# A change to a kernel

A Trainium2 kernel in raw Bass. Each change is traced through the code before it is run; then its result is given, and at the end why.

## The inputs

From the reference program:

~~~python
kernel_name = 'mk_adaln_attn_ffn_d1_seqx_r4_7b1700'
~~~

The reference program's inputs, by name, type and shape:

~~~text
x: float32 [64, 64, 256]
itok_B_0_2: int32 [64]
L0_cond_Wi0: float32 [5, 256, 1024]
L0_cond_Wi1: float32 [5, 256, 1024]
L0_cond_Wo: float32 [5, 1024, 256]
L0_cond_sWi0: float32 [256, 1024]
L0_cond_sWi1: float32 [256, 1024]
L0_cond_sWo: float32 [1024, 256]
L0_cond_g0: float32 [512, 256]
L0_cond_g1: float32 [256, 2]
L0_attn_Wq: float32 [256, 256]
L0_attn_bq: float32 [256]
L0_attn_Wk: float32 [256, 256]
L0_attn_bk: float32 [256]
L0_attn_Wv: float32 [256, 256]
L0_attn_bv: float32 [256]
L0_attn_Wo: float32 [256, 256]
L0_attn_bo: float32 [256]
L0_cond2_expert_wi: float32 [4, 256, 1024]
L0_cond2_expert_wo: float32 [4, 1024, 256]
L0_cond2_share_wi: float32 [3, 256, 1024]
L0_cond2_share_wo: float32 [3, 1024, 256]
L0_cond2_gate_vecs: float32 [3, 4]
L0_cond2_gate_w1: float32 [1024, 256]
L0_cond2_gate_w2: float32 [256, 4]
L0_ffn_rW1: float32 [256, 1024]
L0_ffn_rb1: float32 [1024]
L0_ffn_rW2: float32 [1024, 1024]
L0_ffn_rb2: float32 [1024]
L0_ffn_rW3: float32 [1024, 8]
L0_ffn_rb3: float32 [8]
L0_ffn_eW1: float32 [8, 256, 1024]
L0_ffn_eb1: float32 [8, 1024]
L0_ffn_eW2: float32 [8, 1024, 256]
L0_ffn_eb2: float32 [8, 256]
~~~

## The kernel

This version passes the check below. Parts that the changes do not touch are left out, as marked.

~~~python
import numpy as np
import concourse.bass as bass
from concourse import mybir
from contextlib import ExitStack
F32, F16, BF16, I32, U32 = (mybir.dt.float32, mybir.dt.float16, mybir.dt.bfloat16,
                            mybir.dt.int32, mybir.dt.uint32)
ALU = mybir.AluOpType
ACT = mybir.ActivationFunctionType
AX = mybir.AxisListType
ds = bass.ds
B, S, D, F = 64, 64, 256, 1024
NT = B * S
KC, FC = D // 128, F // 128
H, HD = 16, 16
TYPES, E2 = 3, 4
NE, CAP = 8, int(S / 8 * 1.25)
GB = 4
CH = GB * S
NCH = (B + TYPES * (GB - 1)) // GB
NTP = NT + CH
# ... lines 21 to 24 left out
NA = B // GB
# ... lines 26 to 28 left out
SX, SW = 4.0, 64.0
SH = SX * SW
SO = SH * SW
SY, SA = 16.0, 16.0
SQ = SY * SA
SZ = 8.0
# ... lines 35 to 40 stand in the diff
E_EXP = 3
ATTN_W = 0
# ... lines 43 to 48 left out
def build(nc, a):
    ctx = ExitStack()
    with ctx:
# ... lines 52 to 58 left out
        xh = sb("xh", [128, 2, KC, NTP], F16)
        wstage = sb("wstage", [128, 2, MAT], F32)
        misc = sb("misc", [128, 6656], F32)
        row = sb("row", [128, 128], F32)
        pidx = sb("pidx", [128, 1], F32)
        ident = sb("ident", [128, 128], F32)
# ... lines 65 to 69 left out
        head_mask = sb("head_mask", [128, 8], F32)
# ... lines 71 to 73 left out
        small = sb("small", [128, 232], F32)
        gate_in = sb("gate_in", [128, 4, KC, B + GB], F32)
        gates = sb("gates", [128, B, 4], F32)
        bias = sb("bias", [128, 8 + 16 + 64], F32)
# ... lines 78 to 81 left out
        ps = ctx.enter_context(nc.psum_tensor("ps", [128, 8, 512], F32))
        def region(slot, nbytes, dt, at=0):
# ... lines 84 to 87 left out
        at = [0]
        def attn_buf(nbytes, dt):
            v = region(ATTN_WORK, nbytes, dt, at[0])
            at[0] += nbytes
            assert at[0] <= 8 * SLOT * 2
            return v
        ex = attn_buf(2048, F32).rearrange("p (k n) -> p k n", k=KC)
        sh = attn_buf(2048, F32).rearrange("p (k n) -> p k n", k=KC)
        xin = attn_buf(2048, F32).rearrange("p (k n) -> p k n", k=KC)
        x1 = attn_buf(2048, F32).rearrange("p (k n) -> p k n", k=KC)
# ... lines 98 to 104 stand in the diff
        oh_ = attn_buf(2048, F16).rearrange("p (h k n) -> p h k n", h=2, k=KC)
        def vp(r, j):
            return ps[:, 6 + r, :].rearrange("p (g c) -> p g c", c=2 * HD)[:, :, j * HD:(j + 1) * HD]
        def vb(part, r, j):
# ... lines 109 to 111 left out
        sm = small[:, 32:64].rearrange("p (r n) -> p r n", r=2)
        rs = small[:, 64:96].rearrange("p (r n) -> p r n", r=2)
        h1 = region(H1_SLOT, 16384, F16).rearrange("p (f h n) -> p f h n", f=FC, h=2)
        h2 = region(H2_SLOT, 16384, F16).rearrange("p (f h n) -> p f h n", f=FC, h=2)
        zsrc = region(ZSRC_SLOT, 8192, F32).rearrange("p (j k n) -> p j k n", j=4, k=KC)
# ... lines 117 to 138 left out
        ebf = misc[:, 1024:2048].bitcast(F16).rearrange("p (u b h n) -> p u b h n", u=2, b=2, h=2)
        x1f = misc[:, 2560:3072].rearrange("p (u k n) -> p u k n", u=2, k=KC)
        yo = misc[:, 3072:3584].rearrange("p (u b k n) -> p u b k n", u=2, b=2, k=KC)
        ab = bias[:, 0:8].rearrange("p (w k) -> p w k", w=4)
        rb1, rb2 = bias[:, 8:16], bias[:, 16:24]
        eb1 = bias[:, 24:88]
        rb3 = small[:, 96:104]
        eb1_now = small[:, 104:112]
        itok_i, itok_f, rank = small[0:B, 192:193].bitcast(I32), small[0:B, 193:194], small[0:B, 194:195]
        gate_vec, type_oh, cnt = small[:, 196:208], small[0:B, 208:211], small[:, 212:215]
        starts, nchunks = small[:, 216:219], small[:, 220:223]
        gsum, tmp3 = small[:, 224:227], small[:, 228:231]
# ... lines 151 to 159 left out
        T_START, T_OFFC, T_OFFE, T_POS, T_PERM = 0, 20, 40, 64, 84
        cshare_d = scratch("cshare_d", [128, KC, NTP], F32)
        cexp_d = scratch("cexp_d", [128, KC, NTP], F32)
        x1_d = scratch("x1_d", [128, KC, NT], F32)
        src_d = [scratch(f"src{j}_d", [128, KC, NTP], F32) for j in range(4)]
        eout_d = scratch("eout_d", [NE * PER_E, 2 * D], F16)
        s = {n: sem(n) for n in (
            "iotas", "dve", "small_in", "bias_in", "type_oh", "order_mm", "batch_oh", "perm_mm", "pexp",
# ... lines 168 to 174 stand in the diff
            "w3_in", "w3",
            "oh", "pos_mm", "ssub", "sexp", "slot_oh", "zt_mm", "zt", "dp_mm", "xe_hi", "xe_lo", "ct_mm", "ct",
            "eb1", "eb2_in", "eb2", "m_mm", "m_t", "m_hi", "m_lo", "m_out", "ev", "eo_hi", "eo_lo", "eo_st0", "eo_st1", "eo_st2", "eo_st3",
            "fin_in0", "fin_in1", "fin_mm", "fin", "fin_st0", "fin_st1")}
        class FfnPass:
            def __init__(self, name, iters, n, gated, dynamic, two_experts, slots, need_w, out_d, feat):
# ... lines 181 to 184 left out
                self.l1, self.hi, self.h, self.l2, self.ev, self.feat_done, self.st = (
                    sem(f"{name}_{x}") for x in ("l1", "hi", "hidden", "l2", "evac", "feat", "store"))
# ... lines 187 to 201 left out
        ce = FfnPass("ce", NCH // 2, CH, True, True, False, C_EXP, 12, cexp_d, 0)
        es = [FfnPass(f"s{j}", B // 16, 512, False, False, False, E_SHARE[j], 14 + (0, 3, 5)[j], src_d[1 + j], 1 + j)
# ... lines 204 to 206 left out
        def before(p):
            return {"ce": cs, "s1": es[0], "s2": es[1], "ee": es[2]}.get(p.name)
        def w16(slot, part, col, width=128):
# ... lines 210 to 215 stand in the diff
            nc.gpsimd.iota(row[:, :], [[1, 128]], base=0, channel_multiplier=0,
                           allow_small_or_imprecise_dtypes=True).then_inc(s["iotas"], 1)
            nc.gpsimd.iota(pidx[:, :], [[1, 1]], base=0, channel_multiplier=1,
                           allow_small_or_imprecise_dtypes=True).then_inc(s["iotas"], 1)
            loads = [(a["c_swi0"], 0, SW, None), (a["c_swi1"], 1, SW, None), (a["c_swo"], 2, SW, None)]
# ... lines 221 to 232 left out
            loads += [(a["m_w1"][0], MOE_W[0][0], SW, (es[2].l2, 2 * es[2].iters)), (a["m_w2"][0], MOE_W[0][1], SW, None)]
            for e in range(1, NE):
                wait = (s["slot_oh"], 1) if e == 1 else (s["m_out"], 2 * (e - 1))
# ... lines 236 to 243 stand in the diff
                        pool.wait_ge(s["w_ready"], i)
                    fetch(i + 1)
                if wait is not None:
                    pool.wait_ge(*wait)
                st = wstage[:, i % 2, :]
                hi, lo = (arena[:, slot * SLOT + h * MAT:slot * SLOT + (h + 1) * MAT] for h in (0, 1))
                nc.gpsimd.tensor_scalar(st, st, scale, None, ALU.mult).then_inc(s["wchain"], 1)
                pool.wait_ge(s["wchain"], 2 * i + 1)
# ... lines 252 to 257 stand in the diff
            sp.dma_start(gate_vec, a["gv"].partition_broadcast(128)).then_inc(s["small_in"], 16)
            sp.dma_start(bias[:, :], a["bias"]).then_inc(s["bias_in"], 16)
# ... lines 260 to 264 left out
            def x_group(g, u, fresh=False):
# ... lines 266 to 268 left out
                for j in range(8):
                    load_x(xf[:, u, :, j * S:(j + 1) * S], g * 16 + (8 * u + j)).then_inc(s[f"x_in{u}"], 16)
            def stores(p):
                def store(i, half, n):
# ... lines 273 to 278 left out
                    sp.dma_start(p.out_d[:, :, ds(first, p.n)], outb[:, :, 0:p.n]).then_inc(p.st, 16)
# ... lines 280 to 306 left out
            def exsh(c):
                sp.dma_start(ex, cexp_d[:, :, ds(c * CH, CH)]).then_inc(s["exsh_in"], 16)
                sp.dma_start(sh, cshare_d[:, :, ds(c * CH, CH)]).then_inc(s["exsh_in"], 16)
# ... lines 310 to 325 stand in the diff
            sp.dma_start(misc[:, 4608:6656], a["e_g1"]).then_inc(s["gw_in"], 16)
            sp.dma_start(misc[:, 1024:1032], a["e_g2"]).then_inc(s["gw_in"], 16)
            sp.dma_start(misc[:, 2560:2624], a["r_w3"]).then_inc(s["w3_in"], 16)
            def z_load(k):
                for j in range(4):
                    sp.dma_start(zsrc[:, j, :, :], src_d[j][:, :, ds(k * CH, CH)]).then_inc(s["z_in"], 16)
# ... lines 332 to 344 left out
            with sp.Fori(0, NP // 2) as half_t:
                t = half_t * 2
                for u in range(2):
                    sp.wait_ge(s["fin"], t + (u + 1))
                    sp.wait_ge(s["tables"], 1)
                    for b2 in range(2):
                        b = sp.value_load(tbl[0:1, ds(t * 2 + (2 * u + b2 + T_PERM), 1)], min_val=0, max_val=B - 1)
                        sp.dma_start(a["out"][ds(b, 1)].rearrange("b p (k n) -> p (b k) n", k=KC),
                                     yo[:, u, b2, :, :]).then_inc(s[f"fin_st{u}"], 16)
# ... lines 354 to 356 left out
        def _(pe):
            mm = nc.tensor.matmul
            pe.wait_ge(s["type_oh"], 1)
            mm(ps[:, 0, 0:TYPES], ones[0:B, :], type_oh, start=True, stop=True)
            mm(ps[0:B, 1, 0:TYPES], upper[0:B, 0:B], type_oh, start=True, stop=True).then_inc(s["order_mm"], 1)
            pe.wait_ge(s["batch_oh"], 1)
            mm(ps[0:1, 2, 0:B], pidx[0:B, 0:1], batch_oh, start=True, stop=True).then_inc(s["perm_mm"], 1)
            def ffn(p):
                pe.wait_ge(s["w_ready"], p.need_w)
                if p is cs:
                    pe.wait_ge(s["tables"], 1)
# ... lines 368 to 374 stand in the diff
                def at_chunk(i, half):
                    if not p.dynamic:
                        return 0, (i * 2 + half) * 512
# ... lines 378 to 382 left out
                def weight(off, half, matrix, part, col):
# ... lines 384 to 386 left out
                    return arena[:, ds(off + base, 128)]
                def first(i, st, place):
                    half, f = divmod(st, FC)
# ... lines 390 to 395 stand in the diff
                            for n, (wp, xp) in enumerate(SPLIT):
                                last = mm(ps[:, bank, col:col + p.n], weight(off, half, g, wp, k * F + f * 128),
                                          xh[:, xp, k, ds(start, p.n)],
                                          start=(k == 0 and n == 0), stop=(k == KC - 1 and n == 2))
                    last.then_inc(p.l1, 1)
                def second(i, st, place):
# ... lines 402 to 407 stand in the diff
                            last = mm(ps[:, 4 + 2 * half + m, 0:p.n],
                                      weight(place[0], half, 2 if p.gated else 1, wp, f * D + m * 128),
                                      hid[:, st % 4, hp, 0:p.n], start=(f == 0 and n == 0),
                                      stop=(f == FC - 1 and n == 2))
                    if f == FC - 1:
                        last.then_inc(p.l2, 1)
# ... lines 414 to 450 left out
            def wide_products(dst, w, m, data):
                for k in range(KC):
                    for j, (wp, xp) in enumerate(SPLIT):
                        last = mm(dst, w16(ATTN_W, wp, (w * KC + k) * D + m * 128), data(xp, k),
                                  start=(k == 0 and j == 0), stop=(k == KC - 1 and j == 2))
# ... lines 456 to 494 stand in the diff
                                last = mm(ps[:, 6 + b // 2, (b % 2) * D:(b % 2 + 1) * D],
                                          yd[:, yp, k, b, :, :].rearrange("p r n -> p (r n)"),
                                          w16(ATTN_W, wp, (2 * KC + k) * D, D),
# ... lines 498 to 521 stand in the diff
            with pe.Fori(2, NA) as c:
                attn(c, True, True)
            attn(NA, False, True)
# ... lines 525 to 608 left out
            def expert_in(e, par, st):
                half, f = divmod(st, FC)
# ... lines 611 to 619 left out
            def expert_out(e, par, st):
                half, f = divmod(st, FC)
# ... lines 622 to 668 left out
        def _(act):
            fn = nc.scalar.activation
# ... lines 671 to 678 left out
            def ffn(p):
                def hidden(i, st):
                    act.wait_ge(p.l1, i * 16 + (st + 1))
                    bank, col = p.bank(st, 0)
# ... lines 683 to 688 left out
                def evacuate(i, half):
# ... lines 690 to 692 left out
                    if p.two_experts:
                        if half == 0:
# ... lines 695 to 697 left out
                            fn(outb[:, :, 0:p.n], ps[:, 4:6, 0:p.n], ACT.Copy,
                               scale=wab[:, 0, ds(i, 1)]).then_inc(p.ev, 1)
                        return
                    if not (isinstance(i, int) and i == 0 and half == 0):
                        act.wait_ge(p.st, i * 32 + 16 * half)
                    fn(outb[:, :, 0:p.n], ps[:, 4 + 2 * half:6 + 2 * half, 0:p.n], ACT.Copy,
                       scale=1 / SO).then_inc(p.ev, 1)
# ... lines 705 to 718 left out
            def gate(turn):
                act.wait_ge(s["gsub"], turn)
                fn(gates[:, :, 0:2 * turn], gates[:, :, 0:2 * turn], ACT.Exp).then_inc(s["gexp"], 1)
            ffn(cs)
            ffn(ce)
            gate(1)
            def y_parts(c):
# ... lines 726 to 754 stand in the diff
                    last.then_inc(s["o_hi"], 1)
                if new:
                    act.wait_ge(s["v_mm"], c + 1)
                    for r in range(2):
                        for j in range(2):
# ... lines 760 to 777 stand in the diff
            gate(2)
            def z_parts(k):
                act.wait_ge(s["z_sum"], k + 1)
                act.wait_ge(ee.l2, 2 * ee.iters)
                fn(xh[:, 0, :, ds(k * CH, CH)], zsrc[:, 0, :, :], ACT.Copy, scale=SZ).then_inc(s["z_hi"], 1)
            def rhidden(c, st, fresh):
                act.wait_ge(s["r_mm"], c * 16 + (st + 1))
                if st < FC:
                    src, dst, b_, scale = ps[:, st % 4, :], h1[:, st, 0, :], rb1[:, st:st + 1], 1.0
                else:
                    fo = st - FC
                    src, dst, b_, scale = ps[:, 4 + fo % 2, :], h2[:, fo, 0, :], rb2[:, fo:fo + 1], 1 / SW
# ... lines 790 to 792 left out
                fn(dst, src, ACT.Relu, bias=b_, scale=scale).then_inc(s["r_hi"], 1)
# ... lines 794 to 819 left out
            def ehidden(e, st):
                half, f = divmod(st, FC)
# ... lines 822 to 867 left out
        def _(dve):
            v = nc.vector
            links = [0]
            def link(ins):
                ins.then_inc(s["dve"], 1)
                links[0] += 1
                dve.wait_ge(s["dve"], links[0])
# ... lines 875 to 898 left out
            p0, p1, start, typ, t_ = (scr[:, 96 + 20 * j:116 + 20 * j] for j in range(5))
# ... lines 900 to 917 left out
            def x_group(g, u):
                dve.wait_ge(s["x_hi"], g + 1)
                v.scalar_tensor_tensor(xh[:, 1, :, ds(g * 512, 512)], xf[:, u, :, :], SX, xh[:, 0, :, ds(g * 512, 512)],
                                       ALU.mult, ALU.subtract).then_inc(s["x_lo"], 1)
# ... lines 922 to 942 left out
            link(v.scalar_tensor_tensor(gsum[:, 0:1], half_mask[:, 1:2], -64.0, pidx[:, 0:1], ALU.mult, ALU.add))
            link(v.tensor_scalar(scr[:, 0:64], row[:, 0:64], gsum[:, 0:1], MASKED, ALU.is_gt, ALU.mult))
            v.tensor_copy(causal[:, :, :], scr[:, 0:64].unsqueeze(1).to_broadcast([128, 8, S]))
            link(v.tensor_scalar(t_[:, 0:8], row[:, 0:8], float(HD), pidx[:, 0:1], ALU.mult, ALU.subtract))
            v.tensor_scalar(typ[:, 0:8], t_[:, 0:8], -float(HD), None, ALU.is_gt)
            link(v.tensor_scalar(t_[:, 0:8], t_[:, 0:8], 0.0, None, ALU.is_le))
            v.tensor_tensor(head_mask[:, :], t_[:, 0:8], typ[:, 0:8], ALU.mult)
            dve.wait_ge(s["bias_in"], 32)
            v.tensor_scalar(bias[:, 0:6], bias[:, 0:6], SQ, None, ALU.mult)
            v.tensor_scalar(bias[:, 8:88], bias[:, 8:88], SR, None, ALU.mult).then_inc(s["consts"], 1)
            def ffn(p):
                def hidden(i, st):
                    bank, col = p.bank(st, 1 if p.gated else 0)
                    src, n = ps[:, bank, col:col + p.n], i * 16 + (st + 1)
                    if p.gated:
# ... lines 958 to 960 left out
                        v.tensor_tensor(hid[:, st % 4, 1, 0:p.n], p.fbuf(st), hid[:, st % 4, 0, 0:p.n],
                                        ALU.subtract).then_inc(p.h, 1)
                    else:
                        dve.wait_ge(p.hi, n)
                        v.scalar_tensor_tensor(hid[:, st % 4, 1, 0:p.n], src, 0.0, hid[:, st % 4, 0, 0:p.n],
                                               ALU.max, ALU.subtract).then_inc(p.h, 1)
                def evacuate(i, half):
                    if p.two_experts:
                        if half == 0:
                            return
                        dve.wait_ge(p.l2, i * 2 + 2)
                        dve.wait_ge(p.ev, i * 2 + 1)
                        v.scalar_tensor_tensor(outb[:, :, 0:p.n], ps[:, 6:8, 0:p.n], wab[:, 1, ds(i, 1)],
                                               outb[:, :, 0:p.n], ALU.mult, ALU.add).then_inc(p.ev, 1)
                        dve.wait_ge(p.ev, i * 2 + 2)
                    else:
                        dve.wait_ge(p.ev, i * 2 + (half + 1))
                    nb = p.n // S
                    if p.dynamic:
                        c = i if p.two_experts else i * 2 + half
                        b0 = dve.value_load(tbl[0:1, ds(c + T_POS, 1)], min_val=0, max_val=B)
                    else:
                        b0 = (i * 2 + half) * nb
# ... lines 984 to 998 left out
            def gate(n_out, turn):
# ... lines 1000 to 1011 left out
                v.tensor_tensor(g, logits, over_j, ALU.subtract).then_inc(s["gsub"], 1)
# ... lines 1013 to 1015 left out
                link(v.tensor_tensor(g, g, over_j, ALU.mult))
                dve.sem_inc(s["gates"], 1)
# ... lines 1018 to 1042 stand in the diff
                v.reduce_max(mx[:, r, :], sc, AX.X).then_inc(s["mx"], 1)
# ... lines 1044 to 1087 stand in the diff
                        last = v.scalar_tensor_tensor(oh_[:, 1, m, :], ps[:, 4, m * CH:(m + 1) * CH], ab[:, 2, m:m + 1],
                                                      oh_[:, 0, m, :], ALU.add, ALU.subtract)
                    last.then_inc(s["o_lo"], 1)
                if new:
                    dve.wait_ge(s["v_hi"], c + 1)
                    for r in range(2):
                        for j in range(2):
# ... lines 1095 to 1120 stand in the diff
            gate(4, 2)
            dve.wait_ge(s["w3_in"], 16)
            raw = misc[:, 2560:2624].rearrange("p (f e) -> p f e", f=FC)
            link(v.tensor_scalar(w3[:, 0, :, :], raw, SW, None, ALU.mult))
            v.scalar_tensor_tensor(w3[:, 1, :, :], raw, SW, w3[:, 0, :, :], ALU.mult, ALU.subtract).then_inc(s["w3"], 1)
# ... lines 1126 to 1132 stand in the diff
                                zsrc[:, 0:2, :, :].rearrange("p j k n -> p j (k n)"),
                                zsrc[:, 2:4, :, :].rearrange("p j k n -> p j (k n)"), ALU.add).then_inc(s["zchain"], 1)
                dve.wait_ge(s["zchain"], k * 2 + 2)
                v.tensor_tensor(zsrc[:, 0, :, :], zsrc[:, 0, :, :], zsrc[:, 1, :, :], ALU.add).then_inc(s["z_sum"], 1)
                dve.wait_ge(s["z_hi"], k + 1)
                cols = ds(k * CH, CH)
                v.scalar_tensor_tensor(xh[:, 1, :, cols], zsrc[:, 0, :, :], SZ, xh[:, 0, :, cols],
                                       ALU.mult, ALU.subtract).then_inc(s["z_lo"], 1)
            def logits(c):
                dve.wait_ge(s["l_mm"], c + 1)
                v.scalar_tensor_tensor(logit[:, ds(c * 4, 4), :], ps[:, 6, 0:4 * NE].rearrange("p (t e) -> p t e", t=4),
                                       1 / (SR * SW), rb3.unsqueeze(1).to_broadcast([128, 4, NE]),
                                       ALU.mult, ALU.add).then_inc(s["logit"], 1)
            def router(c, previous, more):
                for st in range(16):
                    dve.wait_ge(s["r_hi"], c * 16 + (st + 1))
                    dst = h1[:, st, :, :] if st < FC else h2[:, st - FC, :, :]
                    v.tensor_tensor(dst[:, 1, :], gt[:, (st % 2) * 512:(st % 2 + 1) * 512], dst[:, 0, :],
                                    ALU.subtract).then_inc(s["r_lo"], 1)
# ... lines 1152 to 1254 left out
def kernel(**inputs):
# ... lines 1256 to 1258 left out
    def rows(w):
        *lead, r, n = w.shape
        return np.ascontiguousarray(np.moveaxis(w.reshape(*lead, r // 128, 128, n), -2, -3)).reshape(*lead, 128, -1)
    def cols(b):
# ... lines 1263 to 1291 left out
~~~

## The check

Each version is built for the chip and then run in the instruction-level simulator with its race detector on. The run must end, and the outputs must be finite and agree with the reference within bounds. A version can fail by a data race, a semaphore race, a deadlock, NaN or inf, wrong values, a read of memory that it has not written, or a refusal by the build. The simulator fills memory that was never written with NaN and refuses most reads of bytes that still belong to an earlier tile.

## Change 1, to the kernel above

~~~diff
--- before.py
+++ after.py
@@ -35,6 +35,7 @@
 SR = SZ * SW
 SEO, SCW = 64.0, 16.0
 MASKED = -1e30
+KBD_DVE = 5
 C_SHARE = (0, 1, 2)
 C_EXP = 3
 E_SHARE = ((12, 13), (1, 2), (11, 14))
@@ -98,7 +99,7 @@
         yd = attn_buf(4096, F16).rearrange("p (h k b r n) -> p h k b r n", h=2, k=KC, b=GB, r=2)
         qh = attn_buf(2048, F16).rearrange("p (h k n) -> p h k n", h=2, k=KC)
         kh = attn_buf(2048, F16).rearrange("p (h k n) -> p h k n", h=2, k=KC)
-        kbd = attn_buf(16384, F16).rearrange("p (h m b n) -> p h m b n", h=2, m=KC, b=GB)
+        kbd = attn_buf(16384, F16).rearrange("p (h m b e n) -> p h m b e n", h=2, m=KC, b=GB, e=8)
         vbd = attn_buf(4096, F16).rearrange("p (h b c) -> p h b c", h=2, b=GB)
         prob = attn_buf(8192, F32).rearrange("p (r n) -> p r n", r=2)
         pt = attn_buf(8192, F16).rearrange("p (r h n) -> p r h n", r=2, h=2)
@@ -168,7 +169,7 @@
             "tables", "consts",
             "w_in", "wchain", "w_ready", "x_in0", "x_in1", "x_hi", "x_lo",
             "gw_in", "grep", "ghid_mm", "ghid", "glog_mm", "gsub", "gexp", "gates",
-            "exsh_in", "y_mul", "y_sum", "y_hi", "y_lo", "y_dup", "qk_mm", "qk_hi", "qk_lo", "kbd", "s_mm",
+            "exsh_in", "y_mul", "y_sum", "y_hi", "y_lo", "qk_mm", "qk_hi", "qk_lo", "kbd", "kbd_act", "s_mm",
             "mx", "sub", "exp", "norm", "p_ready", "t_mm", "pt_hi", "pt_lo", "pv_mm", "o_hi", "o_lo",
             "v_mm", "v_hi", "v_lo", "wo_mm", "xin_in", "xb", "x1", "x1_hi", "x1_lo", "x1_out",
             "z_in", "zchain", "z_sum", "z_hi", "z_lo", "r_mm", "r_t", "r_hi", "r_lo", "l_mm", "logit",
@@ -210,6 +211,16 @@
             lo = slot * SLOT + part * MAT + col
             return arena[:, lo:lo + width]
         SPLIT = ((0, 0), (0, 1), (1, 0))
+        y_twice = ex.rearrange("p k (b n) -> p (k b) n", b=GB).unsqueeze(2).to_broadcast([128, KC * GB, 2, S])
+        def kbd_head(h):
+            return kbd.rearrange("p h m b e n -> p (h m b) e n")[:, :, h, :]
+        kh_batches = kh.rearrange("p h k (b n) -> p (h k b) n", b=GB)
+        def heads(x):
+            return x.rearrange("p (h n) -> p h n", h=H)
+        def weighted(engine, buf, b0, nb, j):
+            b4 = buf.rearrange("p k (b n) -> p k b n", b=nb)
+            g = gates[:, ds(b0, nb), j:j + 1].rearrange("p b j -> p (b j)").unsqueeze(1).unsqueeze(3)
+            return engine.tensor_tensor(b4, b4, g.to_broadcast([128, KC, nb, S]), ALU.mult)
         block = ctx.enter_context(nc.Block())
         @block.gpsimd
         def _(pool):
@@ -236,8 +247,8 @@
                 loads += [(a["m_w1"][e], MOE_W[e % 2][0], SW, wait), (a["m_w2"][e], MOE_W[e % 2][1], SW, None)]
             def fetch(i):
                 pool.dma_start(wstage[:, i % 2, :], loads[i][0]).then_inc(s["w_in"], 16)
-            fetch(0)
-            for i, (_, slot, scale, wait) in enumerate(loads):
+            def cut_up(i):
+                _, slot, scale, wait = loads[i]
                 pool.wait_ge(s["w_in"], 16 * (i + 1))
                 if i + 1 < len(loads):
                     if i >= 1:
@@ -252,6 +263,32 @@
                 nc.gpsimd.tensor_copy(hi, st).then_inc(s["wchain"], 1)
                 pool.wait_ge(s["wchain"], 2 * i + 2)
                 nc.gpsimd.tensor_tensor(lo, st, hi, ALU.subtract).then_inc(s["w_ready"], 1)
+            fetch(0)
+            for i in range(17):
+                cut_up(i)
+            def y_make(c):
+                pool.wait_ge(s["exsh_in"], c * 32 + 32)
+                weighted(nc.gpsimd, ex, c * GB, GB, 0)
+                weighted(nc.gpsimd, sh, c * GB, GB, 1).then_inc(s["y_mul"], 1)
+                pool.wait_ge(s["y_mul"], c + 1)
+                nc.gpsimd.tensor_tensor(ex, ex, sh, ALU.add).then_inc(s["y_sum"], 1)
+            def normalise(c, r):
+                pool.wait_ge(s["norm"], c * 4 + (2 * r - 2))
+                p_ = heads(prob[:, r, :])
+                nc.gpsimd.tensor_tensor(p_, p_, rs[:, r, :].unsqueeze(2).to_broadcast([128, H, S]),
+                                        ALU.mult).then_inc(s["p_ready"], 1)
+            pool.wait_ge(s["gates"], 1)
+            y_make(0)
+            y_make(1)
+            with pool.Fori(1, NA - 1) as c:
+                y_make(c + 1)
+                normalise(c, 0)
+                normalise(c, 1)
+            for c in (NA - 1, NA):
+                normalise(c, 0)
+                normalise(c, 1)
+            for i in range(17, len(loads)):
+                cut_up(i)
         @block.sync
         def _(sp):
             sp.dma_start(itok_i, a["itok"]).then_inc(s["small_in"], 16)
@@ -310,16 +347,23 @@
             def xin_load(c):
                 for j in range(GB):
                     load_x(xin[:, :, j * S:(j + 1) * S], c * GB + j).then_inc(s["xin_in"], 16)
+            def x1_store(c):
+                sp.wait_ge(s["x1_lo"], c + 1)
+                sp.dma_start(x1_d[:, :, ds(c * CH, CH)], x1).then_inc(s["x1_out"], 16)
             exsh(0)
             xin_load(0)
-            with sp.Fori(0, NA - 1) as c:
-                sp.wait_ge(s["y_lo"], c + 1)
-                exsh(c + 1)
-                sp.wait_ge(s["x1_lo"], c + 1)
-                sp.dma_start(x1_d[:, :, ds(c * CH, CH)], x1).then_inc(s["x1_out"], 16)
-                xin_load(c + 1)
-            sp.wait_ge(s["x1_lo"], NA)
-            sp.dma_start(x1_d[:, :, NT - CH:NT], x1).then_inc(s["x1_out"], 16)
+            for c in range(1, 4):
+                sp.wait_ge(s["y_lo"], c)
+                exsh(c)
+            with sp.Fori(2, NA - 2) as c:
+                x1_store(c - 2)
+                xin_load(c - 1)
+                sp.wait_ge(s["y_lo"], c + 2)
+                exsh(c + 2)
+            for c in range(NA - 2, NA + 2):
+                x1_store(c - 2)
+                if c - 1 < NA:
+                    xin_load(c - 1)
             for p in es + [ee]:
                 stores(p)
             sp.wait_ge(s["gates"], 1)
@@ -368,7 +412,7 @@
                 if p is ce:
                     pe.wait_ge(s["consts"], 1)
                 if p is es[0]:
-                    pe.wait_ge(s["x1_lo"], NA)
+                    pe.wait_ge(s["pt_lo"], 4 * NA)
                 prev = before(p)
                 if prev is not None:
                     pe.wait_ge(prev.ev, prev.nev)
@@ -390,6 +434,8 @@
                     off, start = place
                     if p is cs and f == 0:
                         pe.wait_ge(s["x_lo"], i * 2 + (half + 1))
+                    if p is es[0] and f == 0:
+                        pe.wait_ge(s["x1_lo"], i * 4 + (2 * half + 2))
                     for g in range(2 if p.gated else 1):
                         bank, col = p.bank(st, g)
                         for k in range(KC):
@@ -402,6 +448,8 @@
                     half, f = divmod(st, FC)
                     if f == 0 and not (isinstance(i, int) and i == 0):
                         pe.wait_ge(p.ev, i * 2 + (half - 1))
+                    if p is es[0] and isinstance(i, int) and i == 0 and st == 0:
+                        pe.wait_ge(s["x1"], NA)
                     pe.wait_ge(p.h, i * 16 + (st + 1))
                     for m in range(2):
                         for n, (wp, hp) in enumerate(SPLIT):
@@ -456,39 +504,16 @@
                 return last
             def attn(c, new, old):
                 if new:
-                    pe.wait_ge(s["y_dup"], c + 1)
-                    if not isinstance(c, int) or c >= 2:
-                        pe.wait_ge(s["x1"], c - 1)
+                    pe.wait_ge(s["y_lo"], c + 1)
                     for w in range(2):
+                        if w == 1 and (not isinstance(c, int) or c >= 2):
+                            pe.wait_ge(s["x1"], c - 1)
                         for m in range(2):
                             last = wide_products(ps[:, 4 + w, m * CH:(m + 1) * CH], w, m,
                                                  lambda xp, k: yd[:, xp, k, :, 0, :])
-                    last.then_inc(s["qk_mm"], 1)
-                if old:
-                    pe.wait_ge(s["v_lo"], c)
-                    for r in range(2):
-                        pe.wait_ge(s["p_ready"], c * 2 + (r - 1))
-                        for hb in range(2):
-                            if r == 1:
-                                pe.wait_ge(s["pt_lo"], c * 4 + (hb - 3))
-                            for q in range(4):
-                                hp = hb * 4 + q
-                                last = nc.tensor.transpose(ps[:, 6 + hb, q * 128:(q + 1) * 128],
-                                                           prob[:, r, hp * 128:(hp + 1) * 128], ident[:, :])
-                            last.then_inc(s["t_mm"], 1)
-                    if new:
-                        pe.wait_ge(s["qk_lo"], c + 1)
-                    pe.wait_ge(s["pt_lo"], c * 4)
-                    for b in range(GB):
-                        r, b2 = divmod(b, 2)
-                        for hp in range(8):
-                            o, n0 = 32 * (hp % 4), (hp // 4) * CH + b * S
-                            for j, (vp, pp) in enumerate(SPLIT):
-                                col = hp * 128 + b2 * S
-                                last = mm(ps[o:o + 32, 4, n0:n0 + S], vbd[:, vp, b, hp * 32:(hp + 1) * 32],
-                                          pt[:, r, pp, col:col + S], start=(j == 0), stop=(j == 2))
-                    last.then_inc(s["pv_mm"], 1)
-                if new:
+                        last.then_inc(s["qk_mm"], 1)
+                    if old:
+                        pe.wait_ge(s["v_lo"], c)
                     for b in range(GB):
                         for k in range(KC):
                             for j, (yp, wp) in enumerate(SPLIT):
@@ -498,24 +523,52 @@
                                           start=(k == 0 and j == 0), stop=(k == KC - 1 and j == 2))
                     last.then_inc(s["v_mm"], 1)
                 if old:
-                    pe.wait_ge(s["o_lo"], c)
-                    if not new:
-                        pe.wait_ge(s["x1"], c - 1)
-                    for m in range(2):
-                        last = wide_products(ps[:, 5, m * CH:(m + 1) * CH], 3, m, lambda xp, k: oh_[:, xp, k, :])
-                    last.then_inc(s["wo_mm"], 1)
+                    for r in range(2):
+                        pe.wait_ge(s["p_ready"], c * 2 + (r - 1))
+                        for hb in range(2):
+                            for q in range(4):
+                                hp = hb * 4 + q
+                                last = nc.tensor.transpose(ps[:, 2 * r + hb, q * 128:(q + 1) * 128],
+                                                           prob[:, r, hp * 128:(hp + 1) * 128], ident[:, :])
+                            last.then_inc(s["t_mm"], 1)
+                    if new:
+                        pe.wait_ge(s["qk_lo"], c * 2 + 1)
+                    else:
+                        pe.wait_ge(s["v_lo"], c)
+                    for b in range(GB):
+                        r, b2 = divmod(b, 2)
+                        if b2 == 0:
+                            pe.wait_ge(s["pt_lo"], c * 4 + (2 * r - 2))
+                        for hp in range(8):
+                            o, n0 = 32 * (hp % 4), (hp // 4) * CH + b * S
+                            for j, (vp, pp) in enumerate(SPLIT):
+                                col = hp * 128 + b2 * S
+                                last = mm(ps[o:o + 32, 4, n0:n0 + S], vbd[:, vp, b, hp * 32:(hp + 1) * 32],
+                                          pt[:, r, pp, col:col + S], start=(j == 0), stop=(j == 2))
+                    last.then_inc(s["pv_mm"], 1)
                 if new:
                     pe.wait_ge(s["kbd"], c + 1)
+                    pe.wait_ge(s["kbd_act"], c + 1)
                     for r in range(2):
                         for m in range(2):
                             for b2 in range(2):
                                 b = 2 * r + b2
                                 for j, (kp, qp) in enumerate(SPLIT):
                                     mm(ps[b2 * 64:b2 * 64 + 64, 2 * r + m, :], qh[:, qp, m, b * S:(b + 1) * S],
-                                       kbd[:, kp, m, b, :], start=(j == 0), stop=False, skip_group_check=True)
+                                       kbd[:, kp, m, b, :, :].rearrange("p h n -> p (h n)"),
+                                       start=(j == 0), stop=False, skip_group_check=True)
                             last = mm(ps[:, 2 * r + m, :], identb[:, :], causal[:, :, :].rearrange("p h n -> p (h n)"),
                                       start=False, stop=True, skip_group_check=True)
                         last.then_inc(s["s_mm"], 1)
+                if old:
+                    pe.wait_ge(s["o_lo"], c)
+                    if new:
+                        pe.wait_ge(s["qk_lo"], c * 2 + 2)
+                    else:
+                        pe.wait_ge(s["x1"], c - 1)
+                    for m in range(2):
+                        last = wide_products(ps[:, 5, m * CH:(m + 1) * CH], 3, m, lambda xp, k: oh_[:, xp, k, :])
+                    last.then_inc(s["wo_mm"], 1)
             pe.wait_ge(s["w_ready"], 15)
             attn(0, True, False)
             attn(1, True, True)
@@ -726,29 +779,36 @@
                 act.wait_ge(s["y_sum"], c + 1)
                 if not isinstance(c, int) or c > 0:
                     act.wait_ge(s["v_mm"], c)
-                fn(yd[:, 0, :, :, 0, :], ex.rearrange("p k (b n) -> p k b n", b=GB), ACT.Copy,
+                fn(yd[:, 0, :, :, :, :].rearrange("p k b r n -> p (k b) r n"), y_twice, ACT.Copy,
                    scale=SY).then_inc(s["y_hi"], 1)
-            def attn(c, new, old, more):
+            def attn(c, new, old, fin, more):
                 if old:
                     for r in range(2):
                         act.wait_ge(s["sub"], c * 2 + (r - 1))
                         fn(prob[:, r, :], prob[:, r, :], ACT.Exp, scale=0.25 / (SQ * SQ)).then_inc(s["exp"], 1)
+                if fin:
+                    act.wait_ge(s["x1"], c - 1)
+                    act.wait_ge(ce.l2, 2 * ce.iters)
+                    fn(xh[:, 0, :, ds((c - 2) * CH, CH)], x1, ACT.Copy, scale=SX).then_inc(s["x1_hi"], 1)
                 if new:
-                    act.wait_ge(s["qk_mm"], c + 1)
                     for w, dst in enumerate((qh, kh)):
+                        act.wait_ge(s["qk_mm"], c * 2 + (w + 1))
                         for m in range(KC):
                             last = fn(dst[:, 0, m, :], ps[:, 4 + w, m * CH:(m + 1) * CH], ACT.Identity,
                                       bias=ab[:, w, m:m + 1])
-                    last.then_inc(s["qk_hi"], 1)
+                        last.then_inc(s["qk_hi"], 1)
+                    act.wait_ge(s["qk_lo"], c * 2 + 2)
+                    for h in range(KBD_DVE, 8):
+                        last = fn(kbd_head(h), kh_batches, ACT.Copy, scale=head_mask[:, h:h + 1])
+                    last.then_inc(s["kbd_act"], 1)
+                if more:
+                    y_parts(c + 1)
                 if old:
                     for r in range(2):
                         for hb in range(2):
                             act.wait_ge(s["t_mm"], c * 4 + (2 * r + hb - 3))
-                            fn(pt[:, r, 0, hb * 512:(hb + 1) * 512], ps[:, 6 + hb, :], ACT.Copy).then_inc(s["pt_hi"], 1)
-                    act.wait_ge(s["xin_in"], c * 64)
-                    for k in range(KC):
-                        last = fn(xin[:, k, :], xin[:, k, :], ACT.Identity, bias=ab[:, 3, k:k + 1])
-                    last.then_inc(s["xb"], 1)
+                            fn(pt[:, r, 0, hb * 512:(hb + 1) * 512], ps[:, 2 * r + hb, :], ACT.Copy
+                               ).then_inc(s["pt_hi"], 1)
                     act.wait_ge(s["pv_mm"], c)
                     for m in range(KC):
                         last = fn(oh_[:, 0, m, :], ps[:, 4, m * CH:(m + 1) * CH], ACT.Identity, bias=ab[:, 2, m:m + 1])
@@ -760,18 +820,18 @@
                             last = fn(vb(0, r, j), vp(r, j), ACT.Copy, scale=half_mask[:, j:j + 1])
                     last.then_inc(s["v_hi"], 1)
                 if old:
-                    act.wait_ge(s["x1"], c)
-                    act.wait_ge(ce.l2, 2 * ce.iters)
-                    fn(xh[:, 0, :, ds((c - 1) * CH, CH)], x1, ACT.Copy, scale=SX).then_inc(s["x1_hi"], 1)
-                if more:
-                    y_parts(c + 1)
+                    act.wait_ge(s["xin_in"], c * 64)
+                    for k in range(KC):
+                        last = fn(xin[:, k, :], xin[:, k, :], ACT.Identity, bias=ab[:, 3, k:k + 1])
+                    last.then_inc(s["xb"], 1)
             y_parts(0)
-            attn(0, True, False, True)
-            attn(1, True, True, True)
+            attn(0, True, False, False, True)
+            attn(1, True, True, False, True)
             with act.Fori(2, NA - 1) as c:
-                attn(c, True, True, True)
-            attn(NA - 1, True, True, False)
-            attn(NA, False, True, False)
+                attn(c, True, True, True, True)
+            attn(NA - 1, True, True, True, False)
+            attn(NA, False, True, True, False)
+            attn(NA + 1, False, False, True, False)
             for p in es:
                 ffn(p)
             ffn(ee)
@@ -1018,25 +1078,13 @@
             ffn(cs)
             ffn(ce)
             gate(2, 1)
-            def weighted(buf, b0, nb, j):
-                b4 = buf.rearrange("p k (b n) -> p k b n", b=nb)
-                g = gates[:, ds(b0, nb), j:j + 1].rearrange("p b j -> p (b j)").unsqueeze(1).unsqueeze(3)
-                return v.tensor_tensor(b4, b4, g.to_broadcast([128, KC, nb, S]), ALU.mult)
-            def y_make(c):
-                dve.wait_ge(s["exsh_in"], c * 32 + 32)
-                weighted(ex, c * GB, GB, 0)
-                weighted(sh, c * GB, GB, 1).then_inc(s["y_mul"], 1)
-                dve.wait_ge(s["y_mul"], c + 1)
-                v.tensor_tensor(ex, ex, sh, ALU.add).then_inc(s["y_sum"], 1)
+            def y_low(c):
                 dve.wait_ge(s["y_hi"], c + 1)
-                kb = lambda x: x.rearrange("p k b n -> p (k b) n")
-                v.scalar_tensor_tensor(kb(yd[:, 1, :, :, 0, :]), ex.rearrange("p k (b n) -> p (k b) n", b=GB), SY,
-                                       kb(yd[:, 0, :, :, 0, :]), ALU.mult, ALU.subtract).then_inc(s["y_lo"], 1)
-                v.tensor_copy(kb(yd[:, 0, :, :, 1, :]), kb(yd[:, 0, :, :, 0, :]))
-                dve.wait_ge(s["y_lo"], c + 1)
-                v.tensor_copy(kb(yd[:, 1, :, :, 1, :]), kb(yd[:, 1, :, :, 0, :])).then_inc(s["y_dup"], 1)
-            def heads(x):
-                return x.rearrange("p (h n) -> p h n", h=H)
+                two = yd[:, :, :, :, :, :].rearrange("p h k b r n -> p h (k b) r n")
+                for twice in range(2):
+                    last = v.scalar_tensor_tensor(two[:, 1, :, twice, :], ex.rearrange("p k (b n) -> p (k b) n", b=GB), SY,
+                                                  two[:, 0, :, twice, :], ALU.mult, ALU.subtract)
+                last.then_inc(s["y_lo"], 1)
             def softmax_shift(c, r):
                 dve.wait_ge(s["s_mm"], c * 2 + (r - 1))
                 sc = ps[:, 2 * r:2 * r + 2, :].rearrange("p a (h n) -> p (a h) n", n=S)
@@ -1044,44 +1092,54 @@
                 dve.wait_ge(s["mx"], c * 2 + (r - 1))
                 v.tensor_tensor(heads(prob[:, r, :]), sc, mx[:, r, :].unsqueeze(2).to_broadcast([128, H, S]),
                                 ALU.subtract).then_inc(s["sub"], 1)
-            def softmax_norm(c, r):
+            def softmax_sum(c, r):
                 dve.wait_ge(s["exp"], c * 2 + (r - 1))
-                p_ = heads(prob[:, r, :])
-                v.reduce_sum(sm[:, r, :], p_, AX.X).then_inc(s["norm"], 1)
+                v.reduce_sum(sm[:, r, :], heads(prob[:, r, :]), AX.X).then_inc(s["norm"], 1)
                 dve.wait_ge(s["norm"], c * 4 + (2 * r - 3))
                 v.reciprocal(rs[:, r, :], sm[:, r, :]).then_inc(s["norm"], 1)
-                dve.wait_ge(s["norm"], c * 4 + (2 * r - 2))
-                v.tensor_tensor(p_, p_, rs[:, r, :].unsqueeze(2).to_broadcast([128, H, S]),
-                                ALU.mult).then_inc(s["p_ready"], 1)
-            def attn(c, new, old, more):
+            def qk_low(c, w, dst):
+                dve.wait_ge(s["qk_hi"], c * 2 + (w + 1))
+                for m in range(KC):
+                    last = v.scalar_tensor_tensor(dst[:, 1, m, :], ps[:, 4 + w, m * CH:(m + 1) * CH],
+                                                  ab[:, w, m:m + 1], dst[:, 0, m, :], ALU.add, ALU.subtract)
+                last.then_inc(s["qk_lo"], 1)
+            def attn(c, new, old, fin, more):
                 if old:
                     softmax_shift(c, 0)
                     softmax_shift(c, 1)
+                if fin:
+                    dve.wait_ge(s["wo_mm"], c - 1)
+                    dve.wait_ge(s["xb"], c - 1)
+                    if not isinstance(c, int) or c >= 3:
+                        dve.wait_ge(s["x1_lo"], c - 2)
+                        dve.wait_ge(s["x1_out"], c * 16 - 32)
+                    v.scalar_tensor_tensor(x1.rearrange("p k n -> p (k n)"), ps[:, 5, :], 1 / (SQ * SA),
+                                           xin.rearrange("p k n -> p (k n)"), ALU.mult, ALU.add).then_inc(s["x1"], 1)
+                if old:
+                    softmax_sum(c, 0)
+                if fin:
+                    dve.wait_ge(s["x1_hi"], c - 1)
+                    cols = ds((c - 2) * CH, CH)
+                    v.scalar_tensor_tensor(xh[:, 1, :, cols], x1, SX, xh[:, 0, :, cols],
+                                           ALU.mult, ALU.subtract).then_inc(s["x1_lo"], 1)
                 if new:
-                    dve.wait_ge(s["qk_hi"], c + 1)
-                    for w, dst in enumerate((qh, kh)):
-                        for m in range(KC):
-                            last = v.scalar_tensor_tensor(dst[:, 1, m, :], ps[:, 4 + w, m * CH:(m + 1) * CH],
-                                                          ab[:, w, m:m + 1], dst[:, 0, m, :], ALU.add, ALU.subtract)
-                    last.then_inc(s["qk_lo"], 1)
+                    qk_low(c, 0, qh)
                 if old:
-                    softmax_norm(c, 0)
-                    softmax_norm(c, 1)
+                    softmax_sum(c, 1)
                 if new:
-                    dve.wait_ge(s["qk_lo"], c + 1)
-                    for part in range(2):
-                        for m in range(KC):
-                            for h in range(8):
-                                last = v.tensor_scalar(kbd[:, part, m, :, h * S:(h + 1) * S],
-                                                       kh[:, part, m, :].rearrange("p (b n) -> p b n", b=GB),
-                                                       head_mask[:, h:h + 1], None, ALU.mult)
+                    qk_low(c, 1, kh)
+                    dve.wait_ge(s["qk_lo"], c * 2 + 2)
+                    for h in range(KBD_DVE):
+                        last = v.tensor_scalar(kbd_head(h), kh_batches, head_mask[:, h:h + 1], None, ALU.mult)
                     last.then_inc(s["kbd"], 1)
+                if more:
+                    y_low(c + 1)
                 if old:
                     for r in range(2):
                         for hb in range(2):
                             dve.wait_ge(s["pt_hi"], c * 4 + (2 * r + hb - 3))
                             cols = slice(hb * 512, (hb + 1) * 512)
-                            v.tensor_tensor(pt[:, r, 1, cols], ps[:, 6 + hb, :], pt[:, r, 0, cols],
+                            v.tensor_tensor(pt[:, r, 1, cols], ps[:, 2 * r + hb, :], pt[:, r, 0, cols],
                                             ALU.subtract).then_inc(s["pt_lo"], 1)
                     dve.wait_ge(s["o_hi"], c)
                     for m in range(KC):
@@ -1095,26 +1153,14 @@
                             last = v.scalar_tensor_tensor(vb(1, r, j), vp(r, j), half_mask[:, j:j + 1], vb(0, r, j),
                                                           ALU.mult, ALU.subtract)
                     last.then_inc(s["v_lo"], 1)
-                if old:
-                    dve.wait_ge(s["wo_mm"], c)
-                    dve.wait_ge(s["xb"], c)
-                    if not isinstance(c, int) or c >= 2:
-                        dve.wait_ge(s["x1_out"], c * 16 - 16)
-                    v.scalar_tensor_tensor(x1.rearrange("p k n -> p (k n)"), ps[:, 5, :], 1 / (SQ * SA),
-                                           xin.rearrange("p k n -> p (k n)"), ALU.mult, ALU.add).then_inc(s["x1"], 1)
-                    dve.wait_ge(s["x1_hi"], c)
-                    cols = ds((c - 1) * CH, CH)
-                    v.scalar_tensor_tensor(xh[:, 1, :, cols], x1, SX, xh[:, 0, :, cols],
-                                           ALU.mult, ALU.subtract).then_inc(s["x1_lo"], 1)
-                if more:
-                    y_make(c + 1)
-            y_make(0)
-            attn(0, True, False, True)
-            attn(1, True, True, True)
+            y_low(0)
+            attn(0, True, False, False, True)
+            attn(1, True, True, False, True)
             with dve.Fori(2, NA - 1) as c:
-                attn(c, True, True, True)
-            attn(NA - 1, True, True, False)
-            attn(NA, False, True, False)
+                attn(c, True, True, True, True)
+            attn(NA - 1, True, True, True, False)
+            attn(NA, False, True, True, False)
+            attn(NA + 1, False, False, True, False)
             for p in es:
                 ffn(p)
             ffn(ee)
@@ -1126,7 +1172,7 @@
             def z_make(k):
                 dve.wait_ge(s["z_in"], k * 64 + 64)
                 for j in range(4):
-                    last = weighted(zsrc[:, j, :, :], k * GB, GB, j)
+                    last = weighted(v, zsrc[:, j, :, :], k * GB, GB, j)
                 last.then_inc(s["zchain"], 1)
                 dve.wait_ge(s["zchain"], k * 2 + 1)
                 v.tensor_tensor(zsrc[:, 0:2, :, :].rearrange("p j k n -> p j (k n)"),
~~~

### Trace

1. Hunks in order.
- Constant `KBD_DVE = 5`.
- `kbd` gains axis `e`; 2·2·4·8·64 = 8192 fp16 elements = 16384 B, as before.
- Semaphore list: `y_dup` out, `kbd_act` in.
- Shared helpers `y_twice`, `kbd_head`, `kh_batches`, `heads`, `weighted`.
- Pool: weight loads split at 17, with `y_make` and `normalise` between them.
- SP: `exsh` runs ahead, `x1_store(c-2)`, `xin_load(c-1)`.
- PE: `s0` pass starts on `pt_lo`, with per-chunk `x1_lo` waits and one `x1` wait; attention reordered, transposes moved to banks 0-3.
- ACT: duplicated `yd` write, three `kbd` heads, x1 finish one turn later.
- DVE: `y_low`, `softmax_sum`, split `qk_low`, five `kbd` heads, x1 finish later.
- `z_make` passes `v`.

2. Shapes. `y_twice` is [128, 8, 2, 64]; the output `"p k b r n -> p (k b) r n"` is the same. `kbd_head(h)` selects [128, 16, 64], as does `kh_batches`. The matmul slice flattens 8·64 = 512 columns, one bank. Every Pool operand (`ex`, `sh`, `gates`, `prob`, `rs`) is SBUF, so the Trainium skill's GPSIMD page, which bars PSUM, is respected. ACT Copy with a [128,1] scale is already the form of the `vb` write. `head_mask` is written by DVE before any `qk_lo` increment, and ACT waits `qk_lo >= 2c+2` before reading it.

3. Can Pool or SP starve the start? Here NA = 16. SP issues `exsh(0)`, `xin_load(0)`, then `exsh(1)`, `(2)`, `(3)` on `y_lo` 1, 2, 3. DVE gives `y_low(0)` alone, `y_low(1)` in turn 0, `y_low(2)` in turn 1. Turn 1 needs only `xin_in >= 64`, met by `xin_load(0)`. SP trip 2 then waits `x1_lo >= 1`, given early in DVE turn 2, loads xin(1), waits `y_lo >= 4` from later in that turn, and issues `exsh(4)`. Trip 13 issues `exsh(15)`. The tail stores 12..15 and loads 13, 14, 15; total `xin_in` = 1024 = 64·16. No circle.

4. Pool turn c does `y_make(c+1)` before `normalise(c)`. It needs `exsh(c+1)`, hence `y_lo >= c+1`, produced in DVE turn c-1, and SP's `x1_store(c-3)`, whose `x1_lo >= c-2` is also from turn c-1. Thus it never waits on `p_ready(c)`. Its chunks are 0, 1, then 2..15; normalise runs 1..14, 15, 16. Count and order agree.

5. Is `ex` overwritten under a reader? DMA for c+1 follows `y_lo >= c+1`; that write followed `y_hi`, which followed `y_sum`. Both ACT and Pool reads are behind it. Within `y_make`, the multiply of `ex` has no increment, but `y_mul` fires when the later `sh` multiply completes on all cores, and the GPSIMD page has each core take instructions in turn. The Q7 staleness warning concerns reads with no wait; here `pool.wait_ge(s["y_mul"], c + 1)` stands, and operands stay in their own partitions anyway.

6. `prob` and `rs` cross from DVE to Pool. At c=1, `norm` reaches 2 after the first reciprocal and 4 after the second; Pool waits 2 and 4. At c=16 it waits 62 and 64. Next-turn DVE writes of `prob` wait `s_mm`, which PE issues after this turn's transposes, themselves after `p_ready`. The next `rs` write follows the same chain, so Pool's read is finished.

7. Score banks 0-3. Transposes for r write banks 2r and 2r+1 after `p_ready`, which follows `sub`, the last score read. ACT and DVE copy them out; before new scores, PE has waited `pt_lo` at 4c-2 and 4c. At c=1 these are 2 and 4; at c=8, 30 and 32. Each DVE read follows `pt_hi` for that bank, so no two engines share one bank together. `pt` is rewritten only after next-turn transposes, behind the earlier PV matmuls.

8. Bank 4: q at turn c follows PE's `o_lo >= c-1` wait from the previous turn (`kbd` wait at c=1). PV waits `qk_lo >= 2c+1`, the q low part. Bank 5: k waits `x1 >= c-1` from c=2; output product waits `qk_lo >= 2c+2`. In turn 16 it waits `x1 >= 15`. Does the early `x1` wait circle? DVE makes it after `softmax_shift`, needing only previous-turn scores, `wo_mm >= c-1` and `xb >= c-1`; all are from turn c-1.

9. V matmuls now precede PV. Could new V data land in `vbd` under PV? ACT waits `pv_mm >= c` for `o_hi` before its V block, and DVE waits `v_hi`. Banks 6 and 7 are reused only after `v_lo >= c`. The `yd` rewrite waits `v_mm >= c+1` in `y_parts(c+1)`, and PE issued both q and k reads earlier; DVE's low halves follow `y_hi`.

10. `qh`, `kh`, `kbd`: ACT writes q on `qk_mm >= 2c+1`, which PE issues after the previous scores. Those scores waited both `kbd` and `kbd_act`, so both readers of `kh` are done. DVE writes heads 0-4, ACT 5-7; the head blocks are disjoint and together cover eight.

11. x1 finish: turns 2..17 give chunks 0..15. At c=3 DVE waits `x1_lo >= 1` and `x1_out >= 16`, the store of chunk 0; at c=17, 15 and 240. Only c-2 stores can have been issued by then, so the DMA count is full and unambiguous. ACT's read is behind `x1_hi`. The xin reload follows `x1_lo >= c-1`, after xin was consumed.

12. The `s0` pass: chunks of 512 need two x1 chunks each. i=0 half 0 waits 2; half 1 waits 4; i=3 half 1 waits 16. Later x1 writes hit other `xh` columns. Its first layer begins after `pt_lo >= 64`; `p.bank` is left out, but banks 0-3 are free then. The second layer writes 4-7 after `x1 >= 16`, with `o_lo` and `v_lo` already at 16. The placement of `hid` is also left out; ACT could now write it while DVE finishes the last x1 chunk. The old `x1_lo >= NA` wait did not cover the final x1 store either, so nothing printed shows an overlap.

13. Load split: attention needs `w_ready >= 15`, `s1` needs 17, `s2` needs 19. Loads 0..16 suffice for attention, and the remainder runs once Pool leaves it. The waits of loads 15 and 16 are left out. `fetch(17)` only fills `wstage`, unused by the printed attention.

14. Weighing: no circle, short count or open bank was found. The riskiest new access is Pool's in-place `prob` scaling against the next DVE write, closed by the `s_mm` wait in `softmax_shift` behind the transposes. Residual risk lies in the hidden placement of `hid` and the hidden load waits. The forecast is a pass.

Verdict before the run: it passes the check (chance of passing: 82 in 100).

### Result

The version passed the check.

## Why change 1 passed

A near version failed with a data race:

~~~text
PsumBankConflict: PSUM bank conflict (core 0): PE WRITE(ps) and the earlier PE WRITE(ps) both use PSUM bank 0, partitions 0-31, and nothing orders them: the earlier instruction is PE instruction #3810 and engine PE is only synchronized with PE instructions through #3783. PSUM collision: two Tensor Engine matmuls from different row tiles (stationary operands at SBUF partitions 0 and 32, tiling mode 32x64) write the same PSUM bank quadrant (partitions 0-63 and 0-63) without ordering. The PE array runs different row tiles of one tiling mode concurrently; on trn2 this is NRT error 1004 (PSUM_COLLISION) at 4 or more fp32 columns per matmul and silently wrong sums at 1-2 columns.
[cut]
~~~

From that version to this one (the hunks that bear on the fault; 6 others are left out):

~~~diff
--- before.py
+++ after.py
@@ -99,5 +100,5 @@
         qh = attn_buf(2048, F16).rearrange("p (h k n) -> p h k n", h=2, k=KC)
         kh = attn_buf(2048, F16).rearrange("p (h k n) -> p h k n", h=2, k=KC)
-        kbd = attn_buf(4096, F16).rearrange("p (h m b j n) -> p h m b j n", h=2, m=KC, b=GB, j=2)
+        kbd = attn_buf(16384, F16).rearrange("p (h m b e n) -> p h m b e n", h=2, m=KC, b=GB, e=8)
         vbd = attn_buf(4096, F16).rearrange("p (h b c) -> p h b c", h=2, b=GB)
         prob = attn_buf(8192, F32).rearrange("p (r n) -> p r n", r=2)
@@ -546,15 +549,13 @@
                 if new:
                     pe.wait_ge(s["kbd"], c + 1)
+                    pe.wait_ge(s["kbd_act"], c + 1)
                     for r in range(2):
                         for m in range(2):
                             for b2 in range(2):
                                 b = 2 * r + b2
-                                for g in range(4):
-                                    rows = slice(32 * g, 32 * g + 32)
-                                    for j, (kp, qp) in enumerate(SPLIT):
-                                        mm(ps[b2 * 64:b2 * 64 + 64, 2 * r + m, g * 128:(g + 1) * 128],
-                                           qh[rows, qp, m, b * S:(b + 1) * S],
-                                           kbd[rows, kp, m, b, :, :].rearrange("p j n -> p (j n)"),
-                                           start=(j == 0), stop=False, skip_group_check=True)
+                                for j, (kp, qp) in enumerate(SPLIT):
+                                    mm(ps[b2 * 64:b2 * 64 + 64, 2 * r + m, :], qh[:, qp, m, b * S:(b + 1) * S],
+                                       kbd[:, kp, m, b, :, :].rearrange("p h n -> p (h n)"),
+                                       start=(j == 0), stop=False, skip_group_check=True)
                             last = mm(ps[:, 2 * r + m, :], identb[:, :], causal[:, :, :].rearrange("p h n -> p (h n)"),
                                       start=False, stop=True, skip_group_check=True)
@@ -1126,8 +1130,6 @@
                     qk_low(c, 1, kh)
                     dve.wait_ge(s["qk_lo"], c * 2 + 2)
-                    for j in range(2):
-                        last = v.tensor_scalar(kbd.rearrange("p h m b j n -> p (h m b) j n")[:, :, j, :],
-                                               kh.rearrange("p h k (b n) -> p (h k b) n", b=GB),
-                                               pair_mask[:, j:j + 1], None, ALU.mult)
+                    for h in range(KBD_DVE):
+                        last = v.tensor_scalar(kbd_head(h), kh_batches, head_mask[:, h:h + 1], None, ALU.mult)
                     last.then_inc(s["kbd"], 1)
                 if more:
~~~

The easiest break is in the score products. Sixteen-row heads invite the use of short contractions, yet many products land in one bank.

This version contracts over all 128 partitions: `qh[:, qp, m, b * S:(b + 1) * S]` against `kbd[:, kp, m, b, :, :]`. The eight heads stay apart through zeros that `head_mask` puts into `kbd`, not through the array's row tiles. Every score product starts at row 0. The two `b2` halves differ only by column tile (output partitions 0-63 and 64-127), and the closing `identb[:, :]` product also spans all rows. No pair of different row tiles exists.

The near version used `rows = slice(32 * g, 32 * g + 32)` on both operands, while all four `g` wrote `ps[b2 * 64:b2 * 64 + 64, 2 * r + m, ...]`, at different columns of one bank. The message reports operands at partitions 0 and 32, tiling mode 32x64, and bank 0 partitions 0-63 for both. That is likely `g` = 0 and 1 with `b2`, `r` and `m` at 0.

The deciding rule is in the message and on the Trainium skill's PSUM page: different row tiles of one tiling mode may not write one bank quadrant unordered, and queue order on TensorE does not separate them. Disjoint columns do not help. The chip outcome of either version is not run.

The trace in hindsight. The forecast was right. No conclusion is false, but the word "only" in step 8 is: from c=3 DVE's `x1` write also waits `x1_lo >= c-2` and `x1_out >= 16(c-2)`, which step 11 names. Both follow from turn c-1, so there is still no circle. The recounted values hold: `xin_in` 1024, `norm` 62 and 64 at turn 16, `x1_out` 240 at turn 17, and `pt_lo` 30 and 32 at c=8.

Steps 3 to 11 close the semaphore and reuse risks. Step 2 checks only the 512-column width of the score product. No step asks which row tile each PE write uses, so the hazard that the near run exposes was left unexamined.

Step 12 rested on the left-out `p.bank` and placement of `hid`, and step 13 on left-out load waits. The pass settles these for the simulator only.

To carry over. When a change reshapes a masked or block-diagonal matmul operand, check the start partition and height of both operands for every product into one PSUM bank quadrant: unordered products from different row tiles of one tiling mode collide even at disjoint columns.
